# A change to a kernel

A Trainium2 kernel in raw Bass for eight cores. Each change is traced through the code before it is run; then its result is given, and at the end why.

## The inputs

From the reference program:

~~~python
kernel_name = 'mk_adj_resnorm_d2_adj_r2_e01957'
_drawn_inputs = setup_inputs
def setup_inputs(seed: int=0):
    np.random.seed(seed)
    _w = jnp.asarray
    def _rec_inputs():
        import jax
        import jax.numpy as jnp
        _gk = jax.random.key(seed)
        x = -0.0002928 + 1 * jax.random.normal(jax.random.fold_in(_gk, 1), (2048, 512), jnp.float32)
        _a = jax.random.bernoulli(jax.random.fold_in(_gk, 2), 0.000976562, (2048, 2048))
        _a = jnp.logical_or(_a, jnp.swapaxes(_a, -1, -2))
        _a = jnp.logical_or(_a, jnp.eye(2048, dtype=bool))
        _af = _a.astype(jnp.float32)
        adj = _af
        return (x, adj)
    x, adj = _rec_inputs()
    def _L0_gnn_setup():
        import jax, jax.numpy as jnp
        import numpy as np
        N = 2048
        D_IN = 512
        H = 16
        DH = D_IN // H
        ALPHA = 0.2
        MASK_VAL = -65500.0
        key = jax.random.key(seed)
        ks = jax.random.split(key, 7)
        x = jax.random.normal(ks[0], (N, D_IN), dtype=jnp.float32)
        adj = jax.random.randint(ks[1], (N, N), 0, 2).astype(jnp.float32)
        s = 1.0 / np.sqrt(D_IN)
        W_seq = jax.random.normal(ks[2], (D_IN, D_IN), dtype=jnp.float32) * s
        a1 = jax.random.normal(ks[3], (DH,), dtype=jnp.float32) / np.sqrt(DH)
        a2 = jax.random.normal(ks[4], (DH,), dtype=jnp.float32) / np.sqrt(DH)
        W_out = jax.random.normal(ks[5], (D_IN, D_IN), dtype=jnp.float32) * s
        b_out = jax.random.normal(ks[6], (D_IN,), dtype=jnp.float32) * 0.01
        return {'x': x, 'adj': adj, 'W_seq': W_seq, 'a1': a1, 'a2': a2, 'W_out': W_out, 'b_out': b_out}
    _L0_gnn_all = _L0_gnn_setup()
    _L0_gnn_in = {k: v for k, v in _L0_gnn_all.items() if k in ('W_seq', 'a1', 'a2', 'W_out', 'b_out')}
    del _L0_gnn_all
    def _L1_gnn_setup():
        import jax, jax.numpy as jnp
        import numpy as np
        N = 4096
        IN_FEATURES = 512
        OUT_FEATURES = 512
        key = jax.random.key(seed)
        k_x, k_adj, k_w, k_b = jax.random.split(key, 4)
        x = jax.random.normal(k_x, (N, IN_FEATURES), dtype=jnp.float32)
        adj = jax.random.uniform(k_adj, (N, N), dtype=jnp.float32)
        stdv = 1.0 / np.sqrt(OUT_FEATURES)
        weight = jax.random.uniform(k_w, (IN_FEATURES, OUT_FEATURES), dtype=jnp.float32, minval=-stdv, maxval=stdv)
        bias = jax.random.uniform(k_b, (OUT_FEATURES,), dtype=jnp.float32, minval=-stdv, maxval=stdv)
        return {'x': x, 'adj': adj, 'weight': weight, 'bias': bias}
    _L1_gnn_all = _L1_gnn_setup()
    _L1_gnn_in = {k: v for k, v in _L1_gnn_all.items() if k in ('weight', 'bias')}
    del _L1_gnn_all
    return {'x': x, 'adj': adj, 'L0_gnn_W_seq': _L0_gnn_in['W_seq'], 'L0_gnn_a1': _L0_gnn_in['a1'], 'L0_gnn_a2': _L0_gnn_in['a2'], 'L0_gnn_W_out': _L0_gnn_in['W_out'], 'L0_gnn_b_out': _L0_gnn_in['b_out'], 'L1_gnn_weight': _L1_gnn_in['weight'], 'L1_gnn_bias': _L1_gnn_in['bias']}
def setup_inputs(seed=0):
    import zlib
    import numpy as np
    out = dict(_drawn_inputs(seed))
    spreads = {}
    factors = {'L0_gnn_b_out': 3.896, 'L1_gnn_bias': 3.878}
    for name, (base, spread) in spreads.items():
        noise = np.random.default_rng([zlib.crc32(name.encode()), seed]).standard_normal(out[name].shape)
        drawn = base * np.exp(spread * noise) if base else spread * noise
        out[name] = jnp.asarray(drawn.astype(out[name].dtype))
    for name, factor in factors.items():
        out[name] = (out[name] * factor).astype(out[name].dtype)
    return out
~~~

## The kernel

This version passes the check below. Parts that the changes do not touch are left out, as marked.

~~~python
import numpy as np
import concourse.bass as bass
from concourse import mybir
from contextlib import ExitStack
P = 128
N = 2048
D = 512
H = 16
DH = D // H
T = N // P
KC = D // P
CORES = 8
# ... lines 13 to 15 left out
OTHER = T - OT
# ... lines 17 to 23 left out
BUFFERS = 4
ROW = N + K
ORDER = [0, LONG] + list(range(1, RT))
# ... lines 27 to 29 left out
HELPED = (SETS - 2, SETS - 1)
HELP = 3
AHEAD = 6
TABLE = D + 2 * H
BLOCK = 4
# ... lines 35 to 40 stand in the diff
NB = N // CB
C = DH + 1
# ... lines 43 to 45 left out
NCH = T // CH
# ... lines 47 to 51 left out
UP = 64.0
# ... lines 53 to 56 left out
WX = D + 2 * H
# ... lines 58 to 65 left out
class Room:
    def __init__(self, nc, ctx, stage, io):
        self.nc, self.ctx, self.stage, self.sems, self.again = nc, ctx, stage, io["sems"], io["again"]
    def sb(self, name, shape, dt):
        return self.ctx.enter_context(self.nc.sbuf_tensor(name, shape, dt))
    def pb(self, name, shape, dt):
        return self.ctx.enter_context(self.nc.psum_tensor(name, shape, dt))
    def sem(self, name):
        if (self.stage, name) not in self.sems:
            taken = self.again.pop() if self.again else self.nc.alloc_semaphore(f"{self.stage}_{name}")
            self.sems[self.stage, name] = taken
        return self.sems[self.stage, name]
class Kept:
    def __init__(self, nc, ctx, io):
        r = Room(nc, ctx, "kept", io)
        self.sc = r.sb("scores", [P, T, 2, H], fp32)
# ... lines 82 to 85 left out
        self.w16 = [[r.sb(f"w_{m}{w}", [P, KC, D], fp16) for w in ("h", "l")] for m in ("out", "gcn")]
# ... lines 87 to 89 left out
class Lists:
    def __init__(self, nc, ctx, io):
# ... lines 92 to 109 left out
        self.aux_listed_in = r.sem("aux_listed_in")
        self.long_edges_in = r.sem("long_edges_in")
# ... lines 112 to 118 stand in the diff
        self.rows_ended = [edges[:, u] for u in range(ROWS)]
        self.row_ends = edges[:, :, N:ROW]
        self.rest = edges[:, ROWS, 0:N]
        self.rest_ended = edges[:, ROWS]
        self.node = room[:, features + (ROWS + 1) * ROW:features + (ROWS + 1) * ROW + N]
def prepare(nc, kept, lists, io):
    with ExitStack() as ctx:
        r = Room(nc, ctx, "prepare", io)
        sb, pb, sem = r.sb, r.pb, r.sem
        sc = kept.sc
        xs, rows, idx = lists.xs, lists.rows, lists.idx
        xp = [sb(f"x{w}", [P, KC, 2, CB], fp16) for w in ("h", "l")]
        wf = sb("wf", [P, KC, D], fp32)
# ... lines 132 to 136 left out
        wp16 = [sb(f"w{w}", [P, KC, WX], fp16) for w in ("h", "l")]
        av = sb("av", [P, 2, DH], fp32)
        wa = sb("wa", [P, KC, 2 * H], fp32)
# ... lines 140 to 148 stand in the diff
        past = sb("past", [P, OTHER, RT - OT - 1], fp32)
        in_tile = sb("in_tile", [P, OTHER], fp32)
# ... lines 151 to 154 left out
        before = sb("before", [P, P], fp16)
# ... lines 156 to 174 left out
        long_sofar = sb("long_sofar", [P, RT + 1], fp16)
        long_far = sb("long_far", [P, RT], fp32)
# ... lines 177 to 184 stand in the diff
        listed_at = small[:, 16:16 + 2 * (RT - OT)].rearrange("p (q c) -> p q c", c=2)
        seen = small[:, 32:32 + OTHER]
# ... lines 187 to 190 left out
        x_loaded = [sem(f"x_loaded{b}") for b in range(NB)]
# ... lines 192 to 200 left out
        multiplied = sem("multiplied")
        wa_step = sem("wa_step")
# ... lines 203 to 215 stand in the diff
        rank_step = sem("rank_step")
        picked = sem("picked")
# ... lines 218 to 223 left out
        long_step = sem("long_step")
        long_counted = sem("long_counted")
# ... lines 226 to 237 stand in the diff
                return io[name].rearrange("(k p) n -> p k n", p=P)
            sp.dma_start(wf[:], split_rows("w_seq")).then_inc(w_loaded, 16)
# ... lines 240 to 248 left out
            sp.dma_start(w2f[0], split_rows("w_out")).then_inc(w2_loaded[0], 16)
            sp.wait_ge(w_split, KC // 2)
            sp.wait_ge(multiplied, 2 * KC)
            sp.dma_start(w2f[1], split_rows("w_gcn")).then_inc(w2_loaded[1], 16)
            sp.wait_ge(wa_step, KC)
            sp.dma_start(lists.aux[:, 0:OT, :], io["aux"][0:OWN, :].rearrange("(t p) n -> p t n", p=P)
# ... lines 255 to 266 stand in the diff
            nc.gpsimd.memset(warm[:, 0:1], 0.0).then_inc(warmed, 1)
# ... lines 268 to 298 left out
            for k in range(KC):
                for a in range(2):
                    nc.gpsimd.tensor_tensor(prod[k][:, a].rearrange("p (h d) -> p h d", h=H),
                                            wf[:, k].rearrange("p (h d) -> p h d", h=H),
# ... lines 303 to 311 left out
            for t in range(OT, RT):
# ... lines 313 to 319 stand in the diff
                                             ).then_inc(lists.aux_listed_in, 16)
        @block.scalar
        def _(act):
            def x_cut(b):
                act.wait_ge(x_loaded[b], 16)
# ... lines 325 to 345 stand in the diff
                    act.wait_ge(own_edges_in[t], 16)
                else:
                    act.wait_ge(edges_in[t % ROWS], 16 * ((t - OT) // ROWS + 1))
                    act.wait_ge(wa_step, KC)
                if t:
                    act.wait_ge(degreed, t)
                nc.scalar.activation(own16[:, t] if t < OT else junk, rows[t % ROWS], ACT.Copy,
                                     accum_out=degree[:, t:t + 1]).then_inc(degreed, 1)
            def w2_cut(m):
                act.wait_ge(w2_loaded[m], 16)
                nc.scalar.activation(kept.w16[m][0][:], w2f[m], ACT.Copy, scale=UP).then_inc(w2_high[m], 1)
# ... lines 357 to 359 left out
            for k in range(0, KC, 2):
                nc.scalar.activation(wp16[0][:, k:k + 2, 0:D], wf[:, k:k + 2], ACT.Copy, scale=UP).then_inc(w_high, 1)
# ... lines 362 to 407 stand in the diff
                                        ALU.add).then_inc(wa_step, 1)
# ... lines 409 to 414 left out
            for k in range(0, KC, 2):
                dve.wait_ge(w_high, k // 2 + 1)
                nc.vector.scalar_tensor_tensor(wp16[1][:, k:k + 2, 0:D], wf[:, k:k + 2], UP, wp16[0][:, k:k + 2, 0:D],
                                               ALU.mult, ALU.subtract).then_inc(w_split, 1)
            x_low(0)
# ... lines 420 to 425 stand in the diff
            dve.wait_ge(filled, 14)
            nc.vector.tensor_copy(flag16[:, 0:OTHER], flag[:]).then_inc(flag_step, 1)
# ... lines 428 to 433 stand in the diff
            nc.vector.tensor_scalar(lists.verdict[:, 0:1], counts[:, OTHER:OTHER + 1], float(LISTED), None, ALU.is_gt)
# ... lines 435 to 447 left out
                                    spread(ids[:][:, :, None, :], [P, OTHER, RT - OT, 2]), ALU.mult).then_inc(picked, 1)
# ... lines 449 to 456 stand in the diff
                                           ALU.is_equal, ALU.mult).then_inc(idx_step, 1)
# ... lines 458 to 463 left out
            nc.vector.tensor_copy(long_data[:, OT:RT, 0], listed_at[:, :, 0]).then_inc(idx_step, 1)
# ... lines 465 to 479 stand in the diff
            search(4)
# ... lines 481 to 518 left out
            nc.vector.tensor_scalar(lists.idx_s1[:, LONG:LONG + 1], long_pad[:], float(TABLE // H), None, ALU.mult)
            nc.vector.tensor_copy(lists.s1[:, 0:OT], sc[:, 0:OT, 0, :])
        @block.tensor
        def _(pe):
# ... lines 523 to 542 stand in the diff
                pe.wait_ge(long_step, 5)
                nc.tensor.matmul(long_counts, before[:], long16[:], start=True, stop=False)
                nc.tensor.matmul(long_counts, lists.ones16[:], long_sofar[:], start=False, stop=True).then_inc(long_counted, 1)
            def list_long():
                pe.wait_ge(long_picked, RT)
                for t in range(RT):
                    last = nc.tensor.matmul(long_at, long_picks[:, t, :], long_data[:, t, :], start=(t == 0),
                                            stop=(t == RT - 1))
                last.then_inc(long_listed, 1)
                for t in range(RT):
                    last = nc.tensor.transpose(plong[:, t, :], long_picks[:, t, :], kept.idb[:])
# ... lines 554 to 559 stand in the diff
                for t in range(OT):
# ... lines 561 to 590 stand in the diff
        r = Room(nc, ctx, "lists", io)
        sb, pb, sem = r.sb, r.pb, r.sem
        nodes, s1, idx = lists.nodes, lists.s1, lists.idx
        wh, wl = kept.w16[0]
# ... lines 595 to 627 left out
        pacc = [pb(f"pacc{u}", [P, D], fp32) for u in range(4)]
        ph = pb("ph", [P, 2, KC, P], fp16)
        pm = pb("pm", [P, D], fp32)
        pg = [pb(f"pg{u}", [P, 2, OWN], fp32) for u in range(2)]
# ... lines 632 to 683 left out
        x_split = sem("x_split")
# ... lines 685 to 706 left out
        def _(pool):
            def fetch(n):
                for k in range(edges_of(n)):
                    nc.gpsimd.indirect_dma_start(
                        nodes[:, n % BUFFERS, k, :], None, io["table"],
                        bass.IndirectOffsetOnAxis(ap=lists.edges[:, ORDER[n], k:k + 1], axis=0)
                    ).then_inc(nodes_in[n % BUFFERS], 16)
            def fetch_scores(n):
                if ORDER[n] >= OT:
                    nc.gpsimd.indirect_dma_start(
                        s1[:, ORDER[n], :], None, io["table"].rearrange("n (r h) -> (n r) h", h=H),
# ... lines 718 to 730 left out
            def weigh_last(n):
                pool.wait_ge(e_ready, n + 1)
                first, at = by_dve(n), (2 * HELP - 1) * HELPED.index(n)
                for k in range(first, K):
                    v = nodes[:, n % BUFFERS, k, 2 * H:TABLE].rearrange("p (h d) -> p h d", h=H)
                    nc.gpsimd.tensor_tensor(v, v, spread(el[:, n % 2, k, :][:, :, None], [P, H, DH]),
                                            ALU.mult).then_inc(last_weighed, 1)
                for j, k in enumerate(range(first + 1, K)):
                    pool.wait_ge(last_weighed, at + HELP + j)
                    total = nodes[:, n % BUFFERS, first, 2 * H:TABLE]
                    nc.gpsimd.tensor_tensor(total, total, nodes[:, n % BUFFERS, k, 2 * H:TABLE],
                                            ALU.add).then_inc(last_weighed, 1)
            for c, value in enumerate((EPS, -0.5, -1.0)):
# ... lines 744 to 761 left out
        def _(act):
# ... lines 763 to 765 left out
            def x1_high(t):
# ... lines 767 to 770 left out
                nc.scalar.activation(xp[:, u, 0], z[:, u], ACT.Identity, bias=shift[:, u], scale=rs[:, u]).then_inc(x1_ready, 1)
                if t < RT - 1:
                    nc.scalar.activation(x1(t), z[:, u], ACT.Identity, bias=shift[:, u], scale=rs[:, u]).then_inc(x1_ready, 1)
            def high(t):
# ... lines 775 to 778 left out
                nc.scalar.activation(hp[:, u, 0], ht[:, u], ACT.Copy).then_inc(h_high, 1)
            def elu_exp(t):
# ... lines 781 to 784 left out
                nc.scalar.activation(ye[:, u], y[:, u], ACT.Relu, scale=-1.0).then_inc(y_neg, 1)
                act.wait_ge(y_neg, t + 1)
                nc.scalar.activation(ye[:, u], ye[:, u], ACT.Exp, scale=-1.0).then_inc(y_exp, 1)
            def turned(t):
# ... lines 789 to 791 left out
                nc.scalar.activation(h_t[:, t % 2].rearrange("p w k n -> p (w k n)"),
                                     ph[:].rearrange("p w k n -> p (w k n)"), ACT.Copy).then_inc(h_out, 1)
            act.wait_ge(lists.aux_own_in, 16)
            act.wait_ge(lists.aux_listed_in, 16 * (RT - OT))
            nc.scalar.activation(lists.from_own[:], lists.al, ACT.Copy).then_inc(al_high, 1)
            edge_exp(0)
            for n in SLOTS:
                if n - 1 == ORDER.index(LONG):
                    act.wait_ge(den_ready, n)
                    nc.scalar.activation(den16[:, 0], den[:, LONG], ACT.Copy).then_inc(part_high, 1)
                    act.wait_ge(set_summed, n)
                    nc.scalar.activation(part[:, 0], bank(n - 1)[:], ACT.Copy).then_inc(part_high, 1)
# ... lines 804 to 820 left out
            for u in range(2):
# ... lines 822 to 825 left out
                nc.scalar.activation(kept.g16[0][:, 2 * u:2 * u + 2], pg[u][:], ACT.Copy).then_inc(sums_high, 1)
        @block.vector
        def _(dve):
# ... lines 829 to 846 left out
            def edge_low(n):
# ... lines 848 to 850 left out
                nc.vector.tensor_tensor(es[:, u, 0:c], ed[:, u, 0:c], spread(guard[:, s:s + 1, :], [P, c, H]),
                                        ALU.subtract).then_inc(e_low, 1)
# ... lines 853 to 861 left out
            def weigh(n, k):
                if k == 0:
                    dve.wait_ge(e_ready, n + 1)
                at = nodes[:, n % BUFFERS, k, 2 * H:TABLE].rearrange("p (h d) -> p h d", h=H)
                nc.vector.tensor_tensor(at, at, spread(el[:, n % 2, k, :][:, :, None], [P, H, DH]),
# ... lines 867 to 883 left out
            def h_low(t):
                dve.wait_ge(h_high, t + 1)
                nc.vector.tensor_tensor(hp[:, t % 2, 1], ht[:, t % 2], hp[:, t % 2, 0], ALU.subtract).then_inc(h_split, 1)
            def biased(t):
                dve.wait_ge(mixed, t + 1)
                nc.vector.scalar_tensor_tensor(y[:, t % 2], pm[:], 1.0 / UP, kept.bias[:, 0, :], ALU.mult,
# ... lines 890 to 911 left out
            def x_last(t):
                if t == RT - 1:
                    dve.wait_ge(rstd_ready, t + 1)
                    nc.vector.tensor_scalar(x1(t), z[:, t % 2], mv[:, t % 2, 0:1], rs[:, t % 2], ALU.subtract,
                                            ALU.mult).then_inc(x1_ready, 1)
            def x_low(t):
                dve.wait_ge(x1_ready, 2 * t + 2)
                nc.vector.tensor_tensor(xp[:, t % 2, 1], x1(t), xp[:, t % 2, 0], ALU.subtract).then_inc(x_split, 1)
# ... lines 920 to 934 left out
            def bound_scores():
                nc.vector.tensor_reduce(smax[:], kept.sc[:].rearrange("p t s h -> p (s h) t"), AX.X,
# ... lines 937 to 948 left out
            def part_low(n):
                dve.wait_ge(part_high, 1)
                nc.vector.tensor_tensor(den16[:, 1], den[:, LONG], den16[:, 0], ALU.subtract).then_inc(part_split, 1)
                dve.wait_ge(part_high, 2)
                nc.vector.tensor_tensor(part[:, 1], bank(n)[:], part[:, 0], ALU.subtract).then_inc(part_split, 1)
# ... lines 954 to 967 left out
            for n in SLOTS:
# ... lines 969 to 974 left out
                if n >= SETS:
# ... lines 976 to 985 left out
                    do(x_low, norm)
# ... lines 987 to 1011 left out
                do(x_low, norm)
# ... lines 1013 to 1017 left out
            for u in range(2):
                dve.wait_ge(sums_high, u + 1)
                nc.vector.tensor_tensor(kept.g16[1][:, 2 * u:2 * u + 2], pg[u][:], kept.g16[0][:, 2 * u:2 * u + 2],
                                        ALU.subtract)
        @block.tensor
        def _(pe):
            def sum_edges(n, ks):
                last = None
                for k in ks:
# ... lines 1027 to 1035 left out
                    last = nc.tensor.matmul(bank(n)[:], kept.idf[:], nodes[:, n % BUFFERS, k, 2 * H:TABLE], start=(k == 0),
                                            stop=(ORDER[n] == LONG and k == LONG_K - 1))
                return last
            def add_long(t):
                for w in range(2):
                    last = nc.tensor.matmul(bank(ORDER.index(t))[:], lists.long_row[:, t, :], part[:, w], start=False,
                                            stop=(w == 1))
                last.then_inc(summed, 1)
            def h_turn(t):
# ... lines 1045 to 1047 left out
                for w in range(2):
                    for k in range(KC):
                        last = nc.tensor.transpose(ph[:, w, k, :], hp[:, t % 2, w, k * P:(k + 1) * P], kept.idb[:])
                last.then_inc(h_turned, 1)
            def mix(t):
# ... lines 1053 to 1055 left out
                for k in range(KC):
                    for m, (x, w) in enumerate(PARTS):
                        last = nc.tensor.matmul(pm[:], h_t[:, t % 2, x, k, :], (wh, wl)[w][:, k, :],
                                                start=(k == 0 and m == 0), stop=(k == KC - 1 and m == 2))
                last.then_inc(mixed, 1)
            def gather(t):
                pe.wait_ge(x_split, t + 1)
                pe.wait_ge(al_high, 1)
                for k in range(KC):
                    for w in range(2):
                        last = nc.tensor.matmul(pg[k // 2][:, k % 2], xp[:, t % 2, w, k * P:(k + 1) * P],
                                                lists.from_own[:, t, :], start=(t == 0 and w == 0 and k % 2 == 0),
                                                stop=(t == RT - 1 and w == 1), skip_group_check=True)
                    if t == RT - 1 and k == 1:
                        last.then_inc(first_sums, 1)
                last.then_inc(gathered, 1)
# ... lines 1072 to 1080 left out
            for n in SLOTS:
                now = mixed_in(n)
                ks = [] if n >= SETS else range(edges_of(n) if n not in HELPED else by_dve(n) + 1)
                if n - 1 == ORDER.index(LONG):
# ... lines 1085 to 1087 left out
                    for t in range(RT):
                        for w in range(2):
                            last = nc.tensor.matmul(pden[:, t, :], lists.long_row[:, t, :], den16[:, w], start=(w == 0),
                                                    stop=(w == 1))
                    last.then_inc(den_summed, 1)
# ... lines 1093 to 1121 left out
class Dense:
    def __init__(self, nc, ctx, io):
        r = Room(nc, ctx, "dense", io)
        self.V = r.sb("V", [P, T, H, CW], fp16)
        self.adjT = r.sb("adjT", [P, RT, T, P], u8)
        self.S2 = r.sb("S2", [P, H, 2, T], fp32)
# ... lines 1128 to 1137 left out
def dense_values(nc, kept, ways, io):
    with ExitStack() as ctx:
        r = Room(nc, ctx, "dense_values", io)
        sb, pb, sem = r.sb, r.pb, r.sem
        V, S2, sc = ways.V, ways.S2, kept.sc
        xs = V[:].rearrange("p t h c -> p (t h c)")[:, 0:2 * KC * N].bitcast(fp32).rearrange("p (k n) -> p k n", k=KC)
        xp = [sb(f"dx{w}", [P, KC, N], fp16) for w in ("h", "l")]
        wf = sb("dwf", [P, KC, D], fp32)
        wp16 = [sb(f"dw{w}", [P, KC, D], fp16) for w in ("h", "l")]
        vt = sb("vt", [P, 2, H, 2, C], fp32)
        tt = sb("tt", [P, T, H], fp32)
        F = sb("F", [P, 2, T, H], fp32)
        s1r = sb("s1r", [H, N], fp32)
        psq = [pb(f"dpsq{u}", [P, D], fp32) for u in range(2)]
        pst = [pb(f"pst{b}", [H, CB], fp32) for b in range(NB)]
# ... lines 1153 to 1159 left out
        x_high = sem("x_high")
        x_split = sem("x_split")
# ... lines 1162 to 1169 left out
        def _(sp):
            sp.dma_start(wf[:], io["w_seq"].rearrange("(k p) n -> p k n", p=P)).then_inc(w_loaded, 16)
            for k in range(KC):
                sp.dma_start(xs[:, k, :], io["x_t"][k * P:(k + 1) * P, :]).then_inc(x_loaded[k], 16)
            sp.wait_ge(scores_out, NB)
# ... lines 1175 to 1177 left out
        def _(act):
            act.wait_ge(exp_in, 1)
            nc.scalar.activation(F[:, 0], tt[:], ACT.Exp).then_inc(exp_out, 1)
            nc.scalar.activation(F[:, 1], tt[:], ACT.Exp, scale=SLOPE).then_inc(exp_out, 1)
            act.wait_ge(w_loaded, 16)
            nc.scalar.activation(wp16[0][:], wf[:], ACT.Copy, scale=UP).then_inc(w_high, 1)
            for k in range(KC):
                act.wait_ge(x_loaded[k], 16)
                nc.scalar.activation(xp[0][:, k], xs[:, k], ACT.Copy).then_inc(x_high, 1)
            for t in range(T):
                act.wait_ge(scaled, 2 * t + 2)
                nc.scalar.activation(V[:, t, :, 0:CV], vt[:, t % 2].rearrange("p h a c -> p h (a c)"),
                                     ACT.Copy).then_inc(v_high, 1)
        @block.vector
        def _(dve):
            for b in range(NB):
                dve.wait_ge(scores_turned, b + 1)
                nc.vector.tensor_copy(s1r[:, b * CB:(b + 1) * CB], pst[b][:]).then_inc(scores_out, 1)
            nc.vector.tensor_tensor(tt[:], sc[:, :, 1, :], spread(kept.G[:, None, H:2 * H], [P, T, H]),
                                    ALU.subtract).then_inc(exp_in, 1)
            nc.vector.tensor_scalar(S2[:, :, 0, :], sc[:, :, 1, :].rearrange("p t h -> p h t"), -1.0, None, ALU.mult)
            nc.vector.tensor_scalar(S2[:, :, 1, :], sc[:, :, 1, :].rearrange("p t h -> p h t"), STEEP, None, ALU.mult)
            dve.wait_ge(w_high, 1)
            nc.vector.scalar_tensor_tensor(wp16[1][:], wf[:], UP, wp16[0][:], ALU.mult, ALU.subtract).then_inc(w_split, 1)
            for k in range(KC):
                dve.wait_ge(x_high, k + 1)
                nc.vector.tensor_tensor(xp[1][:, k], xs[:, k], xp[0][:, k], ALU.subtract).then_inc(x_split, 1)
            dve.wait_ge(exp_out, 2)
            for t in range(T + 1):
# ... lines 1207 to 1218 left out
                if t:
                    dve.wait_ge(v_high, t)
                    nc.vector.tensor_tensor(V[:, t - 1, :, CV:CW], vt[:, 1 - u].rearrange("p h a c -> p h (a c)"),
                                            V[:, t - 1, :, 0:CV], ALU.subtract).then_inc(v_split, 1)
        @block.tensor
        def _(pe):
            for b in range(NB):
                for t in range(BLOCK):
                    last = nc.tensor.transpose(pst[b][:, t * P:(t + 1) * P], sc[:, BLOCK * b + t, 0, :], kept.idf[:])
                last.then_inc(scores_turned, 1)
            pe.wait_ge(w_split, 1)
            pe.wait_ge(x_split, KC)
            for t in range(T):
                if t >= 2:
                    pe.wait_ge(scaled, 2 * t - 2)
                for k in range(KC):
                    for m, (x, w) in enumerate(PARTS):
                        last = nc.tensor.matmul(psq[t % 2][:], xp[x][:, k, t * P:(t + 1) * P], wp16[w][:, k, :],
                                                start=(k == 0 and m == 0), stop=(k == KC - 1 and m == 2))
                last.then_inc(projected, 1)
def dense_rows(nc, kept, ways, io, half):
    with ExitStack() as ctx:
        r = Room(nc, ctx, "dense_rows", io)
        sb, pb, sem = r.sb, r.pb, r.sem
        AB, adjT = ways.AB, ways.adjT
        at = sb(f"at{half}", [P, 2, N], fp32)
# ... lines 1245 to 1260 left out
        def _(sp):
# ... lines 1262 to 1266 left out
            for t in range(RT):
# ... lines 1268 to 1270 left out
                sp.dma_start(at[:, t % 2], io["adj"][n:n + P, :]).then_inc(edges_in[t % 2], 16)
            sp.wait_ge(heads_in, 32)
        @block.gpsimd
        def _(pool):
            pool.wait_ge(al_in, 16)
            nc.gpsimd.tensor_copy(ways.al[:], alf[:])
            for t in range(RT):
# ... lines 1278 to 1280 left out
                nc.gpsimd.tensor_copy(ab[:, t % 2], at[:, t % 2]).then_inc(edges_cast, 1)
        @block.scalar
        def _(act):
            act.wait_ge(row_step, 4)
            nc.scalar.activation(ea[:], ea[:], ACT.Exp).then_inc(row_exp, 1)
            for t in range(RT):
                for f in range(2):
                    act.wait_ge(edges_turned, 2 * t + f + 1)
                    nc.scalar.activation(adjT[:, t, f * (T // 2):(f + 1) * (T // 2), :], pat[f][:], ACT.Copy,
                                         scale=float(FP8_ONE)).then_inc(edges_out, 1)
        @block.vector
        def _(dve):
# ... lines 1293 to 1297 left out
            nc.vector.tensor_tensor(ea[:, :, 0], t1[:], lr[:], ALU.subtract).then_inc(row_step, 1)
            nc.vector.scalar_tensor_tensor(ea[:, :, 1], t1[:], SLOPE, lr[:], ALU.mult, ALU.subtract).then_inc(row_step, 1)
# ... lines 1300 to 1303 left out
        def _(pe):
            for t in range(RT):
                pe.wait_ge(edges_cast, t + 1)
                for f in range(2):
                    if t:
                        pe.wait_ge(edges_out, 2 * (t - 1) + f + 1)
                    for b in range(T // 2):
                        c = (f * (T // 2) + b) * P
                        last = nc.tensor.transpose(pat[f][:, b, :], ab[:, t % 2, c:c + P], kept.idb[:])
                    last.then_inc(edges_turned, 1)
def dense_way(nc, kept, io):
    sems, halves = io["sems"], ("dense_rows", "dense_attend", "dense_finish")
# ... lines 1316 to 1321 left out
        for half in range(HALVES):
# ... lines 1323 to 1327 left out
def dense_attend(nc, ways, io, half):
    with ExitStack() as ctx:
        r = Room(nc, ctx, "dense_attend", io)
        sb, pb, sem = r.sb, r.pb, r.sem
# ... lines 1332 to 1480 left out
def dense_finish(nc, kept, ways, io, half):
    with ExitStack() as ctx:
        r = Room(nc, ctx, "dense_finish", io)
        sb, pb, sem = r.sb, r.pb, r.sem
# ... lines 1485 to 1512 left out
        first = OT if half == 0 else 0
# ... lines 1514 to 1583 left out
        def _(dve):
# ... lines 1585 to 1609 left out
            def x_low(t):
                dve.wait_ge(x_high, t + 1)
                nc.vector.tensor_tensor(xp[:, t % 2, 1], x1(t), xp[:, t % 2, 0], ALU.subtract).then_inc(x_split, 1)
# ... lines 1613 to 1630 left out
        def _(pe):
            def h_turn(t):
# ... lines 1633 to 1635 left out
                for w in range(2):
                    for k in range(KC):
                        last = nc.tensor.transpose(ph[t % 2][:, w, k, :], hp[:, t % 2, w, k * P:(k + 1) * P], idb[:])
                last.then_inc(h_turned, 1)
            def mix(t):
# ... lines 1641 to 1643 left out
                for k in range(KC):
                    for m, (x, w) in enumerate(PARTS):
                        last = nc.tensor.matmul(pm[t % 2][:], h_t[:, t % 2, x, k, :], (wh, wl)[w][:, k, :],
                                                start=(k == 0 and m == 0), stop=(k == KC - 1 and m == 2))
                last.then_inc(mixed, 1)
            def gather(t):
                pe.wait_ge(x_split, t + 1)
                for k in range(KC):
                    for w in range(2):
                        last = nc.tensor.matmul(pg[k][:], xp[:, t % 2, w, k * P:(k + 1) * P], al[:, t, :],
# ... lines 1654 to 1661 left out
def write_own(nc, kept, io):
    with ExitStack() as ctx:
        r = Room(nc, ctx, "write", io)
        sb, pb, sem = r.sb, r.pb, r.sem
# ... lines 1666 to 1713 left out
        def _(pe):
            for t in range(OT):
                for k in range(KC):
                    for m, (x, w) in enumerate(PARTS):
                        last = nc.tensor.matmul(po[t][:], kept.g16[x][:, k, t * P:(t + 1) * P], (wh, wl)[w][:, k, :],
# ... lines 1719 to 1722 left out
def build_program():
# ... lines 1724 to 1726 left out
    io["table"] = nc.dram_tensor("table", [N, TABLE], fp32, kind="Internal").ap()
# ... lines 1728 to 1730 left out
        kept = Kept(nc, ctx, io)
# ... lines 1732 to 1742 left out
def kernel(x, adj, L0_gnn_W_seq, L0_gnn_a1, L0_gnn_a2, L0_gnn_W_out, L0_gnn_b_out, L1_gnn_weight, L1_gnn_bias):
# ... lines 1744 to 1746 left out
    shared = {"w_seq": L0_gnn_W_seq, "a12": np.concatenate([np.asarray(L0_gnn_a1), np.asarray(L0_gnn_a2)]),
              "w_out": L0_gnn_W_out, "w_gcn": L1_gnn_weight, "biases": np.tile(biases, (P, 1))}
# ... lines 1749 to 1759 left out
~~~

## The check

Each version is built for the chip and then run in the instruction-level simulator with its race detector on. The run must end, and the outputs must be finite and agree with the reference within bounds. A version can fail by a data race, a semaphore race, a deadlock, NaN or inf, wrong values, a read of memory that it has not written, or a refusal by the build. The simulator fills memory that was never written with NaN and refuses most reads of bytes that still belong to an earlier tile.

## Change 1, to the kernel above

~~~diff
--- before.py
+++ after.py
@@ -35,6 +35,8 @@
 STAGED = 8
 AUX = D + OWN
 GROUPS = [(0, 4), (4, 8), (8, 12), (12, 14), (14, 15), (15, 16)]
+PROJECTIONS = 4
+HALVED = (0, 1, 2)
 ROWS = 4
 LONG_ROW = 2
 CB = BLOCK * P
@@ -112,7 +114,8 @@
         features, held = KC * 2 * CB, BUFFERS * K * TABLE
         room = r.sb("room", [P, max(held, features + (ROWS + 1) * ROW + N)], fp32)
         self.nodes = room[:, 0:held].rearrange("p (u k c) -> p u k c", u=BUFFERS, k=K)
-        xs = room[:, 0:features].rearrange("p (u k n) -> p u k n", k=KC, u=2)
+        self.features = room[:, 0:features]
+        xs = self.features.rearrange("p (u k n) -> p u k n", k=KC, u=2)
         self.xs = [xs[:, 0], xs[:, 1], xs[:, 0], self.xr[:, OT:OT + KC]]
         edges = room[:, features:features + (ROWS + 1) * ROW].rearrange("p (u n) -> p u n", n=ROW)
         self.rows = [edges[:, u, 0:N] for u in range(ROWS)]
@@ -140,9 +143,13 @@
         own16 = sb("own16", [P, OT, N], fp16)
         w2f = (own16[:].rearrange("p t n -> p (t n)").bitcast(fp32).rearrange("p (k n) -> p k n", k=KC), wf[:])
         picks = sb("picks", [P, OTHER, P], fp16)
-        staged_room = sb("staged", [P, STAGED, TABLE], fp32)
-        staged_half = [staged_room[:, u:u + BLOCK] for u in range(0, STAGED, BLOCK)]
-        staged = [staged_room[:, u] for u in range(STAGED)]
+        early_staged = sb("staged", [P, STAGED, TABLE], fp32)
+        late_staged = lists.features[:, 0:(T - 1 - STAGED) * TABLE].rearrange("p (u c) -> p u c", c=TABLE)
+        last_staged = wf[:].rearrange("p k n -> p (k n)")[:, 0:TABLE].rearrange("p (u c) -> p u c", u=1)
+        def staged(first, end):
+            if first < STAGED:
+                return early_staged[:, first:end]
+            return late_staged[:, first - STAGED:end - STAGED] if first < T - 1 else last_staged
         ranks = sb("ranks", [P, P], fp16)
         tile_ends = sb("tile_ends", [P, RT - OT - 1], fp32)
         tile_ids = sb("tile_ids", [P, RT - OT], fp32)
@@ -177,8 +184,9 @@
         long_rank = sb("long_rank", [P, RT], fp32)
         long_picks = sb("long_picks", [P, RT, P], fp16)
         long_data = sb("long_data", [P, RT, 2], fp16)
-        psq = [pb(f"psq{u}", [P, D], fp32) for u in range(2)]
-        psc = [pb(f"psc{u}", [P, 2 * H], fp32) for u in range(2)]
+        psq = [pb(f"psq{u}", [P, D], fp32) for u in range(PROJECTIONS)]
+        score_banks = [pb(f"psc{u}", [P, 2, 2 * H], fp32) for u in range(2)]
+        psc = [score_banks[u % 2][:, u // 2] for u in range(PROJECTIONS)]
         small = pb("small", [P, BANK], fp32)
         plong = pb("plong", [P, RT, P], fp16)
         counts = small[:, 0:OTHER + 1]
@@ -203,13 +211,14 @@
         wa_high = sem("wa_high")
         wa_split = sem("wa_split")
         w2_high = [sem(f"w2_high{m}") for m in range(2)]
+        w2_split = sem("w2_split")
         x_high = sem("x_high")
         x_split = sem("x_split")
         projected = sem("projected")
         tile_staged = sem("tile_staged")
         scored = sem("scored")
         tile_scored = sem("tile_scored")
-        table_in = [sem(f"table_in{u}") for u in range(STAGED // BLOCK)]
+        table_in = sem("table_in")
         seen_counted = sem("seen_counted")
         flag_step = sem("flag_step")
         counted = sem("counted")
@@ -226,12 +235,14 @@
         long_picked = sem("long_picked")
         long_listed = sem("long_listed")
         long_turned = sem("long_turned")
+        def splits(blocks):
+            return blocks + len([b for b in HALVED if b < blocks])
         block = ctx.enter_context(nc.Block())
         @block.sync
         def _(sp):
             def load_x(b):
                 if b == 2:
-                    sp.wait_ge(x_split, 2)
+                    sp.wait_ge(x_split, splits(1))
                 sp.dma_start(xs[b], io["x_t"].rearrange("(k p) n -> p k n", p=P)[:, :, b * CB:(b + 1) * CB]
                              ).then_inc(x_loaded[b], 16)
             def split_rows(name):
@@ -255,12 +266,10 @@
                          ).then_inc(lists.aux_own_in, 16)
             table = io["table"].rearrange("(t p) c -> p t c", p=P)
             for first, end in GROUPS:
-                half, at = first // BLOCK % 2, first % BLOCK
                 sp.wait_ge(tile_staged, end)
                 sp.wait_ge(tile_scored, end)
-                sp.dma_start(table[:, first:end, :], staged_half[half][:, at:at + end - first]).then_inc(table_in[half], 16)
-            for half in range(2):
-                sp.wait_ge(table_in[half], 16 * len([g for g in GROUPS if g[0] // BLOCK % 2 == half]))
+                sp.dma_start(table[:, first:end, :], staged(first, end)).then_inc(table_in, 16)
+            sp.wait_ge(table_in, 16 * len(GROUPS))
             sp.wait_ge(bias_loaded, 16)
         @block.gpsimd
         def _(pool):
@@ -313,7 +322,7 @@
                 fetch_edges(t)
             pool.wait_ge(idx_ready, 2)
             pool.wait_ge(wa_step, KC)
-            pool.wait_ge(x_split, NB + 1)
+            pool.wait_ge(x_split, splits(NB))
             for t in range(OT, RT):
                 nc.gpsimd.indirect_dma_start(lists.aux[:, t, :], None, io["aux"],
                                              bass.IndirectOffsetOnAxis(ap=idx_aux[:, t:t + 1], axis=0)
@@ -325,21 +334,21 @@
                 if b >= 2:
                     act.wait_ge(projected, BLOCK * (b - 1))
                     act.wait_ge(scored, BLOCK * (b - 1))
-                for c in np.split(np.arange(CB), 2 if b == 0 else 1):
+                for c in np.split(np.arange(CB), 2 if b in HALVED else 1):
                     at = slice(c[0], c[-1] + 1)
                     nc.scalar.activation(xp[0][:, :, b % 2, at], xs[b][:, :, at], ACT.Copy).then_inc(x_high, 1)
             def stage(t):
                 act.wait_ge(projected, t + 1)
-                if t >= STAGED:
-                    act.wait_ge(table_in[t // BLOCK % 2], 16 * (t // STAGED))
-                nc.scalar.activation(staged[t % STAGED][:, 2 * H:TABLE], psq[t % 2][:], ACT.Copy, scale=1.0 / UP
+                if t == STAGED:
+                    act.wait_ge(x_split, splits(3))
+                if t == T - 1:
+                    act.wait_ge(w2_split, 2)
+                nc.scalar.activation(staged(t, t + 1)[:, 0, 2 * H:TABLE], psq[t % PROJECTIONS][:], ACT.Copy, scale=1.0 / UP
                                      ).then_inc(tile_staged, 1)
             def stage_scores(t):
                 act.wait_ge(scored, t + 1)
-                if t >= STAGED:
-                    act.wait_ge(table_in[t // BLOCK % 2], 16 * (t // STAGED))
-                nc.scalar.activation(sc[:, t].rearrange("p s h -> p (s h)"), psc[t % 2][:], ACT.Copy, scale=1.0 / UP)
-                nc.scalar.activation(staged[t % STAGED][:, 0:2 * H], psc[t % 2][:], ACT.Copy, scale=1.0 / UP
+                nc.scalar.activation(sc[:, t].rearrange("p s h -> p (s h)"), psc[t % PROJECTIONS], ACT.Copy, scale=1.0 / UP)
+                nc.scalar.activation(staged(t, t + 1)[:, 0, 0:2 * H], psc[t % PROJECTIONS], ACT.Copy, scale=1.0 / UP
                                      ).then_inc(tile_scored, 1)
             def count(t):
                 if t < OT:
@@ -362,46 +371,47 @@
             x_cut(0)
             count(0)
             count(1)
+            stage(0)
             x_cut(1)
-            for t in range(BLOCK):
+            for t in range(1, BLOCK):
                 stage(t)
             w2_cut(0)
+            for t in range(BLOCK, AHEAD):
+                stage(t)
             w2_cut(1)
             act.wait_ge(wa_step, KC)
             nc.scalar.activation(wp16[0][:, :, D:WX], wa[:], ACT.Copy, scale=UP).then_inc(wa_high, 1)
-            for t in range(BLOCK, AHEAD):
-                stage(t)
+            stage(AHEAD)
             for t in range(BLOCK):
                 stage_scores(t)
             x_cut(2)
             count(2)
-            stage(AHEAD)
-            count(3)
-            for t in range(AHEAD + 1, 2 * BLOCK):
-                stage(t)
+            stage(AHEAD + 1)
             for t in range(BLOCK, 2 * BLOCK):
                 stage_scores(t)
             x_cut(3)
-            count(4)
-            plan = {9: (count, 5), 11: (count, 6), 13: (count, 7)}
+            count(3)
+            plan = {9: 4, 10: 5, 12: 6, 13: 7}
             for t in range(2 * BLOCK, T):
                 stage(t)
                 stage_scores(t)
                 if t in plan:
-                    plan[t][0](plan[t][1])
+                    count(plan[t])
             act.wait_ge(long_turned, 1)
             nc.scalar.activation(lists.long_row[:], plong[:], ACT.Copy)
         @block.vector
         def _(dve):
-            def x_low(b):
-                for j, c in enumerate(np.split(np.arange(CB), 2 if b == 0 else 1)):
-                    at = slice(c[0], c[-1] + 1)
-                    dve.wait_ge(x_high, b + 2 if b else j + 1)
+            def x_low(b, parts=(0, 1)):
+                halves = np.split(np.arange(CB), 2 if b in HALVED else 1)
+                for j in parts[0:len(halves)]:
+                    at = slice(halves[j][0], halves[j][-1] + 1)
+                    dve.wait_ge(x_high, splits(b) + j + 1)
                     nc.vector.tensor_tensor(xp[1][:, :, b % 2, at], xs[b][:, :, at], xp[0][:, :, b % 2, at],
                                             ALU.subtract).then_inc(x_split, 1)
             def w2_low(m):
                 dve.wait_ge(w2_high[m], 1)
-                nc.vector.scalar_tensor_tensor(kept.w16[m][1][:], w2f[m], UP, kept.w16[m][0][:], ALU.mult, ALU.subtract)
+                nc.vector.scalar_tensor_tensor(kept.w16[m][1][:], w2f[m], UP, kept.w16[m][0][:], ALU.mult, ALU.subtract
+                                               ).then_inc(w2_split, 1)
             def wa_sum(k):
                 dve.wait_ge(multiplied, 2 * k + 2)
                 nc.vector.tensor_reduce(wa[:, k], prod[k].rearrange("p a (h d) -> p (a h) d", h=H), AX.X,
@@ -420,6 +430,7 @@
             dve.wait_ge(filled, 14)
             for t in range(OT):
                 search(t)
+            wa_sum(0)
             dve.wait_ge(seen_counted, 1)
             nc.vector.tensor_scalar(flag[:], seen, 0.0, None, ALU.is_gt).then_inc(flag_step, 1)
             dve.wait_ge(flag_step, 1)
@@ -428,6 +439,7 @@
             nc.vector.tensor_tensor_scan(sofar[:, 1:OTHER + 1], one_each[:], flag[:], 0.0, ALU.mult,
                                          ALU.add).then_inc(flag_step, 1)
             nc.vector.tensor_scalar(far[:], flag[:], -NEVER, NEVER, ALU.mult, ALU.add).then_inc(flag_step, 1)
+            x_low(1, (0,))
             dve.wait_ge(counted, 1)
             dve.wait_ge(flag_step, 4)
             nc.vector.tensor_tensor(rank[:], counts[:, 0:OTHER], far[:], ALU.add).then_inc(flag_step, 1)
@@ -449,8 +461,8 @@
             for t in range(OTHER):
                 nc.vector.tensor_scalar(picks[:, t, :], ranks[:], in_row[:, t:t + 1], None,
                                         ALU.is_equal).then_inc(picked, 1)
-            x_low(1)
-            wa_sum(0)
+            x_low(1, (1,))
+            wa_sum(1)
             dve.wait_ge(listing, 1)
             dve.wait_ge(consts_ready, 11)
             nc.vector.scalar_tensor_tensor(pad_row[:, OT:RT], listed_at[:, :, 1], 0.0, lists.elsewhere[:, OT:RT, 0],
@@ -465,15 +477,15 @@
             dve.wait_ge(idx_step, 3)
             nc.vector.tensor_scalar(lists.idx_s1[:, OT:RT], pad_row[:, OT:RT], float(TABLE // H), None, ALU.mult)
             nc.vector.tensor_tensor(idx_aux[:, OT:RT], listed_at[:, :, 0], pad[:, OT:RT], ALU.add).then_inc(idx_ready, 1)
-            for k in range(1, KC):
+            for k in range(2, KC):
                 wa_sum(k)
             dve.wait_ge(wa_high, 1)
             dve.wait_ge(wa_step, KC)
             nc.vector.scalar_tensor_tensor(wp16[1][:, :, D:WX], wa[:], UP, wp16[0][:, :, D:WX], ALU.mult,
                                            ALU.subtract).then_inc(wa_split, 1)
             w2_low(0)
+            x_low(2)
             w2_low(1)
-            x_low(2)
             search(2)
             search(3)
             x_low(3)
@@ -523,20 +535,21 @@
             def x_tile(x, k, t):
                 return xp[x][:, k, t // BLOCK % 2, t % BLOCK * P:(t % BLOCK + 1) * P]
             def project(t):
-                pe.wait_ge(x_split, t // BLOCK + 2 if t >= BLOCK // 2 else 1)
-                if t >= 2:
-                    pe.wait_ge(tile_staged, t - 1)
+                b = t // BLOCK
+                pe.wait_ge(x_split, splits(b) + 1 if b in HALVED and t % BLOCK < BLOCK // 2 else splits(b + 1))
+                if t >= PROJECTIONS:
+                    pe.wait_ge(tile_staged, t - PROJECTIONS + 1)
                 for k in range(KC):
                     for m, (x, w) in enumerate(PARTS):
-                        last = nc.tensor.matmul(psq[t % 2][:], x_tile(x, k, t), wp16[w][:, k, 0:D],
+                        last = nc.tensor.matmul(psq[t % PROJECTIONS][:], x_tile(x, k, t), wp16[w][:, k, 0:D],
                                                 start=(k == 0 and m == 0), stop=(k == KC - 1 and m == 2))
                 last.then_inc(projected, 1)
             def score(t):
-                if t >= 2:
-                    pe.wait_ge(tile_scored, t - 1)
+                if t >= PROJECTIONS:
+                    pe.wait_ge(tile_scored, t - PROJECTIONS + 1)
                 for k in range(KC):
                     for m, (x, w) in enumerate(PARTS):
-                        last = nc.tensor.matmul(psc[t % 2][:], x_tile(x, k, t), wp16[w][:, k, D:WX],
+                        last = nc.tensor.matmul(psc[t % PROJECTIONS], x_tile(x, k, t), wp16[w][:, k, D:WX],
                                                 start=(k == 0 and m == 0), stop=(k == KC - 1 and m == 2))
                 last.then_inc(scored, 1)
             def count_long():
@@ -554,6 +567,7 @@
                 last.then_inc(long_turned, 1)
             pe.wait_ge(w_split, KC // 2)
             project(0)
+            project(1)
             pe.wait_ge(filled, 14)
             pe.wait_ge(degreed, OT)
             for j in range(OTHER):
@@ -561,30 +575,31 @@
                     last = nc.tensor.matmul(seen[:, j:j + 1], own16[:, t, OWN + j * P:OWN + (j + 1) * P],
                                             lists.ones16[:, 0:1], start=(t == 0), stop=(t == OT - 1))
             last.then_inc(seen_counted, 1)
+            project(2)
             pe.wait_ge(consts_ready, 5)
             pe.wait_ge(flag_step, 3)
             nc.tensor.matmul(counts, before[:], flag16[:], start=True, stop=False)
             nc.tensor.matmul(counts, lists.ones16[:], sofar[:], start=False, stop=True).then_inc(counted, 1)
-            for t in range(1, BLOCK):
-                project(t)
+            project(3)
+            project(4)
             pe.wait_ge(picked, OTHER + 1)
             for t in range(OTHER):
                 last = nc.tensor.matmul(small[:, 16:16 + 2 * (RT - OT)], picks[:, t, :],
                                         tile_data[:, t].rearrange("p q c -> p (q c)"), start=(t == 0), stop=(t == OTHER - 1))
             last.then_inc(listing, 1)
-            for t in range(BLOCK, AHEAD):
+            for t in range(BLOCK + 1, AHEAD + 1):
                 project(t)
             pe.wait_ge(wa_split, 1)
             for t in range(BLOCK):
                 score(t)
-            for t in range(AHEAD, 2 * BLOCK):
-                project(t)
+            project(AHEAD + 1)
             for t in range(BLOCK, 2 * BLOCK):
                 score(t)
             for t in range(2 * BLOCK, T):
                 project(t)
                 score(t)
-            count_long()
+                if t == T - 2:
+                    count_long()
             list_long()
 def attend_lists(nc, kept, lists, io):
     with ExitStack() as ctx:
~~~

### Trace

1. The hunks in order.
 - Constants: `PROJECTIONS = 4`, `HALVED = (0, 1, 2)`.
 - Lists: names `self.features`, the first 4096 fp32 of `room`.
 - Staging: `staged(first, end)` over `early_staged` (tiles 0-7), `late_staged` (8-14, in features) and `last_staged` (15, in `wf`).
 - PSUM: four `psq`, plus two `score_banks` holding four `psc`.
 - Semaphores: adds `w2_split`, one `table_in`, and `splits()`.
 - SP: `load_x(2)` threshold, table stores.
 - Pool: `x_split` threshold.
 - ACT: halves in `x_cut`, new waits in `stage`, waits gone from `stage_scores`, new order of `count`.
 - DVE: `x_low` in parts, `wa_sum` and `w2_low` order.
 - PE: waits lag by four, projections moved, `count_long` moved to after tile 14.

2. `splits(b)` by hand: splits(1)=2, splits(2)=4, splits(3)=6, splits(4)=7. ACT cuts blocks 0,1,2,3 and raises `x_high` to 2,4,6,7. DVE calls `x_low(0)`, `x_low(1, (0,))`, `x_low(1, (1,))`, `x_low(2)`, `x_low(3)`, so `x_split` rises in that same order. For block 3 `halves` has one entry and the wait is 7. `project(4)` waits for 3 and reads the first half of block 1; `project(6)` waits for 4; `project(8)` for 5; `project(12)` for 7. Pool's `splits(NB)` is 7, the full total. These counts agree.

3. Does `load_x(2)` overwrite block 0 too early? It waits for `x_split` 2, both low halves, and each low half waited for its high half. `xp` slot 0 is reused by `x_cut(2)` only after `projected` 4 and `scored` 4, and `x_low(2)` follows that cut through `x_high`. No fault there.

4. Does late staging fit and does it hit live features? 7*544 = 3808 of 4096 elements. `stage(8)` waits `x_split >= 6`, so the low parts of blocks 0-2 are done, and their high parts before them. Block 3 is in `xr`. The groups map to late[0:4], late[4:6], late[6:7] and last[0:1]. The node fetches come in the next stage, and SP waits `table_in` 96, six stores of 16. Closed.

5. `last_staged` takes 544 of the 2048 elements of `wf`, which holds `w_gcn` by then. `stage(15)` waits `w2_split >= 2`; DVE's second increment comes from `w2_low(1)`, the last printed reader, and it waited `w2_high[1]`. `stage_scores(15)` follows `stage(15)` on ACT and touches columns 0:32 only. Early slots are written once per tile, so the removed `table_in` reuse waits protected nothing that remains.

6. Can the new order deadlock?
 - `stage(0)` needs only `project(0)`, which needs one low half.
 - `x_cut(1)` follows and permits `x_low(1, (0,))` at `x_high` 3. That stands ahead of DVE's `counted`, but its inputs need nothing from `counted`.
 - `project(4)` needs `tile_staged` 1 and `x_split` 3. `listing` follows, then `wa_sum(2..3)`, `wa_high` and `wa_split`.
 - ACT needs projections 4 and 5 before `wa_high`; PE issues 5 and 6 before waiting `wa_split`.
 - `x_cut(3)` needs `scored` 8, and scores 4-7 drain through `stage_scores(0..3)`, issued earlier.
 - `count(7)` at t=13 precedes PE's `count_long` after tile 14.
 The printed lines hold no cycle; the waits inside `search` and `fetch_edges` are left out.

7. PSUM space: four `psq` of 2 KiB, two score tensors of 256 bytes, `small` and `plong`. With each tensor rounded to a bank this is 4+2+1+1 = 8, the whole PSUM but not beyond it.

8. `psq` reuse: `project(t)` waits `tile_staged, t - PROJECTIONS + 1`. For t=4 that is 1, so `stage(0)` has read bank 0; for t=15 it is 12, so `stage(11)` has read bank 3. The four buffers are four whole banks, so tiles t-3 to t-1 being read are elsewhere.

9. `psc` differs: `psc = [score_banks[u % 2][:, u // 2] for u in range(PROJECTIONS)]`. psc0 and psc2 are bytes 0-127 and 128-255 of one bank; psc1 and psc3 are the same in the other. The bytes are disjoint, so no value is overwritten. `start=True` of `score(2)` clears the written-bits of psc0 too, but that group is finished and the clear leaves its data readable. Values are safe in this respect.

10. Are the accesses to one bank ordered? `score(2)` is issued under `for t in range(BLOCK): score(t)`, and its wait is behind `if t >= PROJECTIONS`, so there is none. `stage_scores(0)` starts at `scored` 1 and reads `psc[0]` twice on ACT. PE meanwhile finishes `score(1)` and starts writing psc2 in the bank ACT is reading. Previously `score(2)` waited `tile_scored` 1, after both reads of tile 0.

11. Could another wait supply the order? `score(1)`, `score(2)` and `score(3)` follow `wa_split` with no wait between. ACT may still be in `stage(AHEAD)` or in the first read. In the middle, `score(6)` waits `tile_scored` 3, which covers tile 2; tile 4, in psc0 and the same bank as psc2, is not covered. In the last loop, `project(14)` waits `tile_staged` 11, so `stage(10)` is done and, by ACT's order, `stage_scores(9)` before it; `score(14)` waits `tile_scored` 11. Neither covers `stage_scores(12)`, which reads psc0 while `score(14)` writes psc2. All 128 partitions are used, so quadrants do not separate them.

12. The Trainium skill's page "PSUM — Partial Sum Buffer" states that a TensorE write and a ScalarE read of one bank and quadrant at the same time collide even at different columns, and that guarding must be by bank, not by address. The alternation of banks separates neighbouring tiles t and t+1, but a lag of four admits t and t+2 together. The rest of the printed code keeps bank order; for example `first_sums` is raised when one whole `pg` bank is complete.

13. Weighing: the split counts, the staging aliases and the printed wait order hold. The one fault found is the unordered PE write and ACT read of a score bank, first possible at `score(2)` against `stage_scores(0)`. It depends on the detector treating a bank as one resource; with byte granularity alone the disjoint columns would go through. The forecast is a PSUM bank conflict.

Verdict before the run: it fails with a data race (chance of passing: 33 in 100).

### Result

The version failed with a data race.

~~~text
PsumBankConflict: PSUM bank conflict (core 0): Activation READ(psc0) and the earlier PE WRITE(psc0) both use PSUM bank 4, partitions 0-31, and nothing orders them: the earlier instruction is PE instruction #164 and engine Activation is only synchronized with PE instructions through #140.
Prior Instruction I-618 :  PE Matmult out=[dt.float32@psc0_set+32:[[64, 128], [1, 32]]] in=[dt.float16@wh_set+2144:[[2176, 128], [1, 32]], dt.float16@xl_set+3328:[[4096, 128], [1, 128]]] start_tensor_calc=False stop_tensor_calc=True tile_size=(128, 128) tile_position=(0, 0)  update:S[prepare_scored]++1
Current Instruction I-197 : ACT Activation out=[dt.float32@scores_set:[[512, 128], [1, 32]]] in=[dt.float32@psc0_set:[[64, 128], [1, 32]], 0, 0.015625, 0] func=ActivationFunctionType.Copy 
~~~

## Trying a fix

Step 10 found it: PE #164 is the last matmul of `score(2)`, writing `psc0_set+32`; `stage_scores(0)` reads bank 4 synchronized only through #140, the end of `score(0)`. Restoring the two-tile lag in `score` orders every bank reuse; all eight banks are occupied.

~~~diff
--- before.py
+++ after.py
@@ -546,6 +546,6 @@
                 last.then_inc(projected, 1)
             def score(t):
-                if t >= PROJECTIONS:
-                    pe.wait_ge(tile_scored, t - PROJECTIONS + 1)
+                if t >= len(score_banks):
+                    pe.wait_ge(tile_scored, t - len(score_banks) + 1)
                 for k in range(KC):
                     for m, (x, w) in enumerate(PARTS):
~~~

Every `score(t)` now follows both ACT reads of tile t-2, the last user of its bank. The added waits close no cycle: `stage(AHEAD)` needs `project(6)`, which PE issues before any score, and `score(14)` needs only `stage_scores(12)`, which precedes `count(7)`. The four projection banks keep their lag. The remaining risk is a second fault in the moved searches or the staging aliases that this early stop hid. Chance of passing: 86 in 100.

The patched version passed the check.

The run confirms that the two-tile wait in `score`, on the shared banks, ends the conflict; the patched version was not run on a chip. It cures the fault with no order beyond bank reuse, and gives up the four-tile score lag, so the extra score slots allow no further overlap. The forecast speaks of "the moved searches", but `search(2)` and `search(3)` kept their order; `x_low(2)` moved ahead of `w2_low(1)`. No other printed place needs the same repair.

## Why change 1 failed

Two engines' accesses to one PSUM bank and quadrant need an order, disjoint columns included; the rule comes from the conflict message and the Trainium skill's PSUM page. Before the change, `if t >= 2` with `pe.wait_ge(tile_scored, t - 1)` supplied it. On a chip, by that page, coinciding accesses give a collision error and wrong read data, so harm is possible there; no chip run is shown.

The trace in hindsight. Steps 9 to 12 decided it; step 10 named the exact pair. The result settles step 13's doubt whether the detector treats a bank as one resource: it does. The patched version keeps the packed score banks, the staging aliases, the split counts and the new order, so the simulator run supports steps 2 to 9. Step 6 rested in part on left-out waits inside `search` and `fetch_edges`. Step 11's later pairs were not run separately; the one patched wait covers them too.

To carry over. When PSUM buffers are deepened by packing several into one bank, recount each writer's wait against the other engines' accesses to every tile in that bank and quadrant, not only to its own columns.
